# A change to a kernel

A Trainium2 kernel in raw Bass. Each change is traced through the code before it is run; then its result is given, and at the end why.

## The inputs

The reference program's inputs, by name, type and shape:

~~~text
x: float32 [32, 56, 56, 256]
L0_conv_dw_kernel: float32 [3, 3, 1, 256]
L0_conv_dw_bias: float32 [256]
L0_conv_pw_kernel: float32 [1, 1, 256, 256]
L0_conv_pw_bias: float32 [256]
L0_conv_gamma: float32 [256]
L0_conv_beta: float32 [256]
L0_conv_moving_mean: float32 [256]
L0_conv_moving_var: float32 [256]
L1_conv_w1: float32 [512, 512]
L1_conv_b1: float32 [512]
L1_conv_w2: float32 [512]
L1_conv_b2: float32 []
L1_conv_w_y: float32 [256]
~~~

## The kernel

This version passes the check below. Parts that the changes do not touch are left out, as marked.

~~~python
import numpy as np
from contextlib import ExitStack
import concourse.bass as bass
from concourse import mybir
B, H, W, C = 32, 56, 56, 256
HID = 512
P = 128
CK = C // P
NB = 16
HALVES = B // NB
WI = P // NB
T = W // WI
COLS = W * NB
PADX = 2
RROW = (W + 2 * PADX) * NB
# ... lines 16 to 30 stand in the diff
OUT_OF_RANGE = B * H * W
def ring_point(r, i):
    if i < 0 or i >= max(1, 8 * r):
        return None
# ... lines 35 to 43 left out
        for level in range(STAGE_LEVELS * s, STAGE_LEVELS * (s + 1)):
            seq += [(level, g) for g in range(GROUPS - 1 - s, -1, -1)]
    return seq
def shape_tables():
# ... lines 48 to 52 left out
    coef = np.zeros((P, TILES * WIN), np.float32)
    wrap = np.zeros((P, LEVELS // BODY_LEVELS), np.float32)
    img = np.arange(B)
    for c, (level, g) in enumerate(tile_sequence()):
        for q in range(Q):
            r = RINGS - Q + 1 - Q * g + q
            rows = slice(B * q, B * (q + 1))
# ... lines 60 to 63 left out
            t = level + 1
            at = ring_point(r, t) if r >= 1 and g < GROUPS else None
            if at is None:
                continue
            y, x = at
            near = [where[p] for p in ((y - 1, x), (y + 1, x), (y, x - 1), (y, x + 1)) if p in where]
            before = [p for p in near if p < (r, t)]
# ... lines 71 to 83 stand in the diff
        side[:, j] = 1.0 / np.where(wi == edge, inner - 1, inner)
# ... lines 85 to 93 stand in the diff
            return ctx.enter_context(nc.sbuf_tensor(name, shape, dt))
        def sem(name):
            return ctx.enter_context(nc.semaphore(name))
        x_tok = sb("x_tok", [P, X_SLOTS, T * C])
        relu_rows = sb("relu_rows", [P, R_SLOTS, CK, RROW])
        dw_rows = sb("dw_rows", [P, D_SLOTS, CK, DROW])
        nsum = sb("nsum", [P, N_SLOTS, CK, COLS])
        gn_out = sb("gn_out", [P, O_SLOTS, T, 2 * C])
        ident = sb("ident", [P, P])
# ... lines 103 to 110 stand in the diff
        b2_col = sb("b2_col", [P, 1])
        side_sb = sb("side_sb", [P, 4])
        bias_rows = sb("bias_rows", [P, C + HID], bf16)
# ... lines 114 to 124 stand in the diff
        assert TILES * WIN + GROUPS * HIST * 2 <= R_SLOTS * CK * RROW
        dd = dw_rows[:, :, :, :].rearrange("p a b c -> p (a b c)")
        row_sb = dd[0:1, 0:TILES * Q].bitcast(i32)
        oo = gn_out[:, :, :, :].rearrange("p a b c -> p (a b c)")
        def part(n, k, size):
            at = part.at
# ... lines 131 to 142 stand in the diff
        o = 9 * C
        w1b = su[:, o:o + CK * HID].rearrange("p (k n) -> p k n", k=CK); o += CK * HID
        pw_t = su[:, o:o + CK * C].rearrange("p (k n) -> p k n", k=CK); o += CK * C
        dwb_b = su[:, o:o + CK * P].rearrange("p (k n) -> p k n", k=CK); o += CK * P
        cst_b = su[:, o:o + CK * P].rearrange("p (k n) -> p k n", k=CK); o += CK * P
# ... lines 148 to 153 stand in the diff
        psum = ctx.enter_context(nc.psum_tensor("psum", [P, 8, 512], f32))
        x_ps = psum[:, 0:2, :].rearrange("p a n -> p (a n)")
        cv_ps = psum[:, 2:4, :]
        CH = COLS // 2
        x_in = [sem(f"x_in{i}") for i in range(X_SLOTS)]
        wts_in = sem("wts_in")
        setup_pe, setup_v, setup_a, setup_p = sem("setup_pe"), sem("setup_v"), sem("setup_a"), sem("setup_p")
        x_transposed = sem("x_transposed")
        row_ready = sem("row_ready")
        centre_ready = sem("centre_ready")
        centre_read = sem("centre_read")
        conv_step = sem("conv_step")
        dw_ready = sem("dw_ready")
        nsum_ready = sem("nsum_ready")
        gn_ready = sem("gn_ready")
        gn_copied = sem("gn_copied")
# ... lines 170 to 190 stand in the diff
        out_rows = out.rearrange("b h w c -> (b h w) c")
        N_W = 17
        def row_steps(eng, step):
            with eng.Fori(0, HALVES) as h:
                for k in range(UNROLL):
                    step(h, k, k)
                with eng.Fori(1, H // UNROLL) as j:
                    for k in range(UNROLL):
                        step(h, j * UNROLL + k, UNROLL + k)
                for k in range(H, LAST_STEP + 1):
                    step(h, k, k)
        def levels(eng, tile):
            c0 = 1
# ... lines 204 to 217 stand in the diff
            bc = lambda a, n: a.partition_broadcast(P)
            loads = [
                (gam, bc(gamma, C)), (bet, bc(beta, C)), (mme, bc(mmean, C)), (mva, bc(mvar, C)),
# ... lines 221 to 227 stand in the diff
            for dst, src in loads:
                sp.dma_start(dst, src).then_inc(wts_in, 16)
            for k in range(CK):
                sp.dma_start(taps[:, k, :], dwk.rearrange("a b o (k p) -> k p (a b o)", p=P)[k],
                             allow_slow_non_contiguous=True).then_inc(wts_in, 16)
            sp.dma_start(dwb_c, dwb.rearrange("(k p) -> p k", p=P),
                         allow_slow_non_contiguous=True).then_inc(wts_in, 16)
            sp.wait_ge(setup_pe, 7)
            def step(h, k, kk):
                if kk < H:
# ... lines 238 to 245 stand in the diff
                             ).then_inc(stored[zz % O_SLOTS], 16)
            with sp.Fori(0, HALVES) as h:
                for k in range(UNROLL):
                    step(h, k, k)
                with sp.Fori(1, H // UNROLL) as j:
                    for k in range(UNROLL):
                        step(h, j * UNROLL + k, UNROLL + k)
                for k in range(H, LAST_STEP + 3):
                    step(h, k, k)
            for i in range(O_SLOTS):
                sp.wait_ge(stored[i], 16 + 16 * HALVES * (H // O_SLOTS))
            sp.dma_start(row_sb, load_row).then_inc(tabs_in, 16)
# ... lines 258 to 275 stand in the diff
            pool.memset(relu_rows[:, :, :, :], 0.0)
            pool.memset(dw_rows[:, :, :, :], 0.0)
            pool.memset(s_col[:, :], 0.0).then_inc(setup_p, 1)
            pool.wait_ge(setup_p, 2)
            pool.affine_select(out=ident[:, :], in_=ident[:, :], compare_op=ALU.not_equal, fill=1.0,
                               base=0, pattern=[[-1, P]], channel_multiplier=1).then_inc(setup_p, 1)
            for i in range(O_SLOTS):
# ... lines 283 to 313 stand in the diff
                act.sem_inc(stored[i], 16)
# ... lines 315 to 380 stand in the diff
            def link(ins):
                done[0] += 1
                ins.then_inc(setup_v, 1)
                dve.wait_ge(setup_v, done[0])
            dve.wait_ge(wts_in, 16 * (N_W + 1))
            link(dve.tensor_scalar(t0, mva, EPS, None, ALU.add))
# ... lines 387 to 408 left out
            link(dve.tensor_tensor(cst, cst, psum[:, 0, 0:C], ALU.add))
            assert done[0] == SETUP_CST
            dve.wait_ge(setup_pe, 2)
            link(dve.tensor_copy(pw_t[:, 0, :], psum[:, 1, 0:C]))
            link(dve.tensor_copy(pw_t[:, 1, :], psum[:, 1, C:2 * C]))
            link(dve.tensor_copy(cst_b, psum[:, 2, 0:C].rearrange("p (k n) -> p k n", k=CK)))
# ... lines 415 to 422 stand in the diff
            link(dve.tensor_copy(brow[:, 0:C], cst))
            link(dve.tensor_tensor(brow[:, C:C + HID], b1_r, psum[:, 7, :], ALU.add))
            for i, p in enumerate((0, 32, 64)):
                link(dve.tensor_copy(bias_rows[p:p + 1, :], brow[p:p + 1, :]))
                if i < 2:
                    for p2 in (0, 32, 64)[i + 1:]:
                        link(dve.tensor_copy(bias_rows[p2:p2 + 1, :], brow[p2:p2 + 1, :]))
                        link(dve.tensor_tensor(brow2[p2:p2 + 1, :], brow[p2:p2 + 1, :],
                                               bias_rows[p2:p2 + 1, :], ALU.subtract))
                        link(dve.tensor_copy(brow[p2:p2 + 1, :], brow2[p2:p2 + 1, :]))
            assert done[0] == SETUP_V
            dve.sem_inc(dw_ready, 1)
# ... lines 435 to 488 stand in the diff
                    step(h, k, k)
                first = half_ops(UNROLL)
                body = half_ops(2 * UNROLL) - first
                with dve.Fori(1, H // UNROLL) as j:
                    ops["n"] = h * HALF_OPS + (first - body) + j * body
                    for k in range(UNROLL):
                        step(h, j * UNROLL + k, UNROLL + k)
                ops["n"] = h * HALF_OPS + half_ops(H)
                for k in range(H, LAST_STEP + 1):
# ... lines 498 to 560 stand in the diff
            for k in range(CK):
                last = pe.matmul(psum[:, 0, 0:C], dwb_b[:, k, :], pw[:, k, :], start=k == 0, stop=k == CK - 1)
            last.then_inc(setup_pe, 1)
            pe.wait_ge(setup_v, SETUP_CST)
            for k in range(CK):
                for m in range(CK):
                    pe.transpose(psum[:, 1, C * m + P * k:C * m + P * (k + 1)], pw[:, k, P * m:P * (m + 1)], ident[:, :])
            for k in range(CK):
                pe.transpose(psum[:, 2, P * k:P * (k + 1)], cst[:, P * k:P * (k + 1)], ident[:, :])
                last = pe.transpose(psum[:, 2, C + P * k:C + P * (k + 1)], wy_row[:, P * k:P * (k + 1)], ident[:, :])
            last.then_inc(setup_pe, 1)
            pe.wait_ge(setup_v, SETUP_T)
            for k in range(CK):
                for m in range(CK):
                    last = pe.matmul(psum[:, 4 + k, :], pw_t[:, m, P * k:P * (k + 1)], w1b[:, m, :],
                                     start=m == 0, stop=m == CK - 1)
            last.then_inc(setup_pe, 1)
            for bank, lhs in ((6, wy_b), (7, cst_b)):
                for m in range(CK):
                    last = pe.matmul(psum[:, bank, :], lhs[:, m, :], w1b[:, m, :], start=m == 0, stop=m == CK - 1)
                last.then_inc(setup_pe, 1)
            pe.wait_ge(setup_v, SETUP_V)
# ... lines 583 to 589 stand in the diff
                pe.wait_ge(row_ready, 1 + h * (2 * H) + 2 * k + c)
                for t in range(T):
                    last = pe.transpose(x_ps[:, P * t:P * (t + 1)],
                                        x_tok[:, kk % X_SLOTS, t * C + c * P:t * C + (c + 1) * P], ident[:, :])
                last.then_inc(x_transposed, 1)
            def centre_taps(h, y, yy, c):
                pe.wait_ge(row_ready, 1 + h * (2 * H) + 2 * y + 2)
                pe.wait_ge(centre_read, 1 + h * (2 * H) + 2 * y + c)
                for half in range(2):
                    for kx in range(3):
                        at = 2 * kx * NB + half * CH
                        last = pe.matmul(cv_ps[:, half, 0:CH], diag[:, c, kx, :],
                                         relu_rows[:, yy % R_SLOTS, c, at:at + CH], start=kx == 0, stop=kx == 2)
                last.then_inc(centre_ready, 1)
            def to_tokens(h, z, zz, i):
                if i == 0:
                    pe.wait_ge(nsum_ready, h * H + z + 1)
                pe.wait_ge(gn_copied, 1 + h * (4 * H) + (4 * z + i - 1 if zz or i else 0))
                for t in range(2 * i, min(2 * i + 2, T)):
                    bank = 4 + 2 * (i % 2) + t % 2
                    pe.matmul(psum[:, bank, 0:C], pick[:, :], bias_rows[:, 0:C], start=True, stop=False)
                    for c in range(CK):
                        pe.matmul(psum[:, bank, 0:C], dw_rows[:, zz % D_SLOTS, c, NB + P * t:NB + P * (t + 1)],
                                  pw[:, c, :], start=False, stop=c == CK - 1)
                    for c in range(CK):
                        last = pe.transpose(psum[:, bank, C + P * c:C + P * (c + 1)],
# ... lines 616 to 676 stand in the diff
           "L1_conv_w1", "L1_conv_b1", "L1_conv_w2", "L1_conv_b2", "L1_conv_w_y"]
def kernel(**inputs):
    import concourse.bacc as bacc
# ... lines 680 to 685 left out
    for n, a in named:
        arrays[n] = a
        aps.append(nc.dram_tensor(n, a.shape, mybir.dt.from_np(a.dtype), kind="ExternalInput").ap())
# ... lines 689 to 693 left out
~~~

## The check

Each version is built for the chip and then run in the instruction-level simulator with its race detector on. The run must end, and the outputs must be finite and agree with the reference within bounds. A version can fail by a data race, a semaphore race, a deadlock, NaN or inf, wrong values, a read of memory that it has not written, or a refusal by the build. The simulator fills memory that was never written with NaN and refuses most reads of bytes that still belong to an earlier tile.

## Change 1, to the kernel above

~~~diff
--- before.py
+++ after.py
@@ -16,15 +16,17 @@
 DROW = (W + 2) * NB
 R_SLOTS, D_SLOTS, X_SLOTS, N_SLOTS, O_SLOTS = 8, 4, 2, 2, 2
 UNROLL = 8
-LAST_STEP = H + 4
+LAST_STEP = H + 5
 EPS = 1e-3
 RINGS = H // 2
 Q = P // B
 GROUPS = RINGS // Q
 LEVELS = 8 * RINGS
 STAGE_LEVELS = LEVELS // GROUPS
-BODY_LEVELS = 4
+BODY_LEVELS = 8
+U_SLOTS, TILE_SLOTS, OUT_SLOTS, AHEAD = 4, 8, 4, 2
 TILES = 1 + sum(STAGE_LEVELS * (GROUPS - s) for s in range(GROUPS))
+WRAP_LEVEL = 6
 WIN = 13
 PAD = 7
 HIST = PAD + LEVELS + 1
@@ -71,13 +73,14 @@
             for r2, i2 in before:
                 if t == 8 * r - 1 and i2 == 0:
                     assert before.count((r, 0)) == 1 and before.count((r - 1, 0)) == 1
-                    assert level % BODY_LEVELS == 2 and g == GROUPS - 1 - level // STAGE_LEVELS
+                    assert level % BODY_LEVELS == WRAP_LEVEL and g == GROUPS - 1 - level // STAGE_LEVELS
                     wrap[rows, level // BODY_LEVELS] = 1.0 / len(near)
                     continue
                 d = t - i2
                 assert (r2 == r and d == 1) or (r2 == r - 1 and 1 <= d <= 7)
                 col = WIN - 2 if r2 == r else WIN - 1 - 2 * (d - 1)
-                coef[rows, c * WIN + col] = 1.0 / len(near)
+                n = GROUPS - level // STAGE_LEVELS
+                coef[rows, (c - n + 1 + 2 * g) * WIN + col] = 1.0 / len(near)
     side = np.zeros((P, 4), np.float32)
     wi = np.arange(P) // NB
     for j, (edge, inner) in enumerate(((0, 4), (WI - 1, 4), (0, 3), (WI - 1, 3))):
@@ -85,9 +88,11 @@
     return load_row, store_row, coef, wrap, side
 def build(nc, x, dwk, dwb, pwk, pwb, gamma, beta, mmean, mvar, w1, b1, w2, b2, wy,
           load_row, store_row, coef, wrap, side, scratch, out):
-    f32, bf16, i32 = mybir.dt.float32, mybir.dt.bfloat16, mybir.dt.int32
+    f32, f32r = mybir.dt.float32, mybir.dt.float32r
+    bf16, i32 = mybir.dt.bfloat16, mybir.dt.int32
     ALU = mybir.AluOpType
     ACT = mybir.ActivationFunctionType
+    AX = mybir.AxisListType
     ctx = ExitStack()
     with ctx:
         def sb(name, shape, dt=f32):
@@ -103,8 +108,10 @@
         pw = sb("pw", [P, CK, C])
         taps = sb("taps", [P, CK, 9])
         diag = sb("diag", [P, CK, 3, P])
-        w1_g = sb("w1_g", [P, CK, HID])
-        w1_n = sb("w1_n", [P, CK, HID])
+        w1_hi = sb("w1_hi", [P, 2 * CK, HID], f32r)
+        w1_lo = sb("w1_lo", [P, 2 * CK, HID], f32r)
+        u_hi = sb("u_hi", [P, U_SLOTS, 2 * C], f32r)
+        u_lo = sb("u_lo", [P, U_SLOTS, 2 * C], f32r)
         v_row = sb("v_row", [P, HID])
         w2_row = sb("w2_row", [P, HID])
         wy_row = sb("wy_row", [P, C])
@@ -114,11 +121,11 @@
         pick = sb("pick", [P, P], bf16)
         store_idx = sb("store_idx", [P, TILES], i32)
         s_col = sb("s_col", [P, GROUPS])
-        y_col = sb("y_col", [P, 2])
+        y_lvl = sb("y_lvl", [P, 2, GROUPS])
         wrap_tmp = sb("wrap_tmp", [P, 1])
-        win_tmp = sb("win_tmp", [P, WIN])
+        win_tmp = sb("win_tmp", [P, GROUPS, WIN])
         wrap_sb = sb("wrap_sb", [P, LEVELS // BODY_LEVELS])
-        idx_col = sb("idx_col", [P, 4], i32)
+        idx_col = sb("idx_col", [P, OUT_SLOTS], i32)
         rr = relu_rows[:, :, :, :].rearrange("p a b c -> p (a b c)")
         coef_sb = rr[:, 0:TILES * WIN]
         hist = rr[:, TILES * WIN:TILES * WIN + GROUPS * HIST * 2].rearrange("p (g n) -> p g n", g=GROUPS)
@@ -131,12 +138,11 @@
             part.at += k * size
             return oo[:, at:at + k * size].rearrange("p (k n) -> p k n", k=k)
         part.at = 0
-        x_tile = part("x_tile", 4, 2 * C)
-        u_t = part("u_t", 2, 2 * C)
+        x_tile = part("x_tile", TILE_SLOTS, 2 * C)
         pre_s = part("pre_s", 2, HID)
         th = part("th", 2, HID)
-        o_tile = part("o_tile", 4, C)
-        prod = part("prod", 1, HID)
+        o_tile = part("o_tile", OUT_SLOTS, C)
+        prod = x_tok[:, 0, 0:HID]
         assert part.at <= O_SLOTS * T * 2 * C
         su = gn_out[:, :, :, :].rearrange("p a b c -> p (a b c)")
         gam, bet, mme, mva, pwb_r, inv, cst, t0, t1 = (su[:, C * i:C * (i + 1)] for i in range(9))
@@ -148,6 +154,7 @@
         wy_b = su[:, o:o + CK * P].rearrange("p (k n) -> p k n", k=CK); o += CK * P
         b1_r = su[:, o:o + HID]; o += HID
         dwb_c = su[:, o:o + CK]; o += CK
+        w1a = su[:, o:o + CK * HID].rearrange("p (k n) -> p k n", k=CK); o += CK * HID
         brow = x_tok[:, 0, 0:C + HID]
         brow2 = x_tok[:, 0, C + HID:2 * (C + HID)]
         assert o <= O_SLOTS * T * 2 * C
@@ -170,21 +177,23 @@
         stored = [sem(f"stored{i}") for i in range(O_SLOTS)]
         tabs_in = sem("tabs_in")
         hist_zero = sem("hist_zero")
-        tile_in = [sem(f"tile_in{i}") for i in range(4)]
+        tile_in = [sem(f"tile_in{i}") for i in range(TILE_SLOTS)]
         u_ready = sem("u_ready")
-        ut_ready = sem("ut_ready")
+        hi_ready = sem("hi_ready")
+        lo_ready = sem("lo_ready")
         pre_ready = sem("pre_ready")
         pres_ready = sem("pres_ready")
         th_ready = sem("th_ready")
         y_ready = sem("y_ready")
         hist_ready = sem("hist_ready")
+        win_ready = sem("win_ready")
         s_ready = sem("s_ready")
         wrap_step = sem("wrap_step")
         out_ready = sem("out_ready")
         idx_ready = sem("idx_ready")
         out_stored = sem("out_stored")
         pool_gate = sem("pool_gate")
-        tile_out = [sem(f"tile_out{i}") for i in range(4)]
+        tile_out = [sem(f"tile_out{i}") for i in range(OUT_SLOTS)]
         x_v = x.rearrange("b h (w t) c -> h b w (t c)", t=T)
         sc_rows = scratch.rearrange("h w b t n -> (h w b t) n")
         sc_v = scratch.rearrange("h w (b a) t n -> h (w b) a (t n)", a=HALVES)
@@ -204,14 +213,20 @@
             for s in range(GROUPS):
                 n = GROUPS - s
                 iters = STAGE_LEVELS // BODY_LEVELS
-                with eng.Fori(0, iters) as it:
+                def body(it):
                     for l in range(BODY_LEVELS):
                         for j in range(n):
-                            k = l * n + j
-                            tile(c0 + k + it * (BODY_LEVELS * n), c0 + k,
-                                 (c0 + k) // 4 + it * n, s * STAGE_LEVELS + it * BODY_LEVELS + l,
-                                 n, j, l, s * iters + it)
+                            cc = c0 + l * n + j
+                            tile(cc + it * (BODY_LEVELS * n), cc, it,
+                                 s * STAGE_LEVELS + it * BODY_LEVELS + l, n, j, l, s * iters + it)
+                last_stage = s == GROUPS - 1
+                with eng.Fori(0, iters - last_stage) as it:
+                    body(it)
+                if last_stage:
+                    body(iters - 1)
                 c0 += STAGE_LEVELS * n
+        def times(cc, it, n, slots):
+            return cc // slots + it * (BODY_LEVELS * n // slots)
         block = ctx.enter_context(nc.Block())
         @block.sync
         def _(sp):
@@ -221,7 +236,7 @@
                 (pwb_r, bc(pwb, C)), (wy_row[:, :], bc(wy, C)), (w2_row[:, :], bc(w2, HID)),
                 (b1_r, bc(b1, HID)), (b2_col[:, :], bc(b2, 1)),
                 (pw[:, :, :], pwk.rearrange("a b (k p) n -> p (a b k) n", p=P)),
-                (w1_g[:, :, :], w1[0:C, :].rearrange("(k p) n -> p k n", p=P)),
+                (w1a, w1[0:C, :].rearrange("(k p) n -> p k n", p=P)),
                 (w1b, w1[C:2 * C, :].rearrange("(k p) n -> p k n", p=P)),
                 (side_sb[:, :], side), (store_idx[:, :], store_row), (wrap_sb[:, :], wrap),
             ]
@@ -238,8 +253,8 @@
                     sp.wait_ge(x_transposed, 1 + h * (2 * H) + (2 * k - 2 if kk >= 2 else 0))
                     sp.dma_start(x_tok[:, kk % X_SLOTS, :],
                                  x_v[k, bass.ds(h, NB, HALVES), :, :]).then_inc(x_in[kk % X_SLOTS], 16)
-                if kk >= 7:
-                    store(h, k - 7, kk - 7)
+                if kk >= 8:
+                    store(h, k - 8, kk - 8)
             def store(h, z, zz):
                 sp.wait_ge(gn_copied, 1 + h * (4 * H) + 4 * z + 4)
                 sp.dma_start(sc_v[z, :, h, :], gn_out[:, zz % O_SLOTS, :, :].rearrange("p t n -> p (t n)")
@@ -258,18 +273,18 @@
             sp.dma_start(coef_sb, coef).then_inc(tabs_in, 16)
             sp.wait_ge(tabs_in, 32)
             regs = [sp.alloc_register(f"row{q}") for q in range(Q)]
-            def load(c, cc, per_slot, *_):
+            def load(c, cc, *_):
                 sp.load(regs, row_sb[0:1, bass.ds(c * Q, Q)])
                 sp.wait_ge(out_ready, c + 1)
                 for q in range(Q):
                     row = sp.snap(regs[q], min_val=0, max_val=(H * WI - 1) * B * T + T - 1)
-                    sp.dma_start(x_tile[B * q:B * (q + 1), cc % 4, :],
-                                 sc_rows[bass.ds(row, B, T), :]).then_inc(tile_in[cc % 4], 16)
-            load(0, 0, 0)
+                    sp.dma_start(x_tile[B * q:B * (q + 1), cc % TILE_SLOTS, :],
+                                 sc_rows[bass.ds(row, B, T), :]).then_inc(tile_in[cc % TILE_SLOTS], 16)
+            load(0, 0)
             levels(sp, load)
         @block.gpsimd
         def _(pool):
-            pool.sem_inc(out_stored, 4)
+            pool.sem_inc(out_stored, OUT_SLOTS)
             pool.memset(ident[:, :], 0.0).then_inc(setup_p, 1)
             pool.memset(pick[:, :], 0.0)
             pool.memset(bias_rows[:, :], 0.0)
@@ -283,31 +298,30 @@
                 pool.wait_ge(stored[i], 16 + 16 * HALVES * (H // O_SLOTS))
             pool.memset(hist, 0.0).then_inc(hist_zero, 1)
             pool.wait_ge(wts_in, 16 * (N_W + 1))
-            def store(c, cc, per_slot, *_):
+            def store(c, cc, it, level, n, *_):
+                slot = cc % OUT_SLOTS
                 pool.wait_ge(out_stored, c + 1)
                 pool.sem_inc(pool_gate, 1)
-                pool.tensor_copy(idx_col[:, cc % 4:cc % 4 + 1], store_idx[:, bass.ds(c, 1)]).then_inc(idx_ready, 1)
+                pool.tensor_copy(idx_col[:, slot:slot + 1], store_idx[:, bass.ds(c, 1)]).then_inc(idx_ready, 1)
                 pool.wait_ge(idx_ready, c + 1)
                 pool.sem_inc(pool_gate, 1)
-                pool.wait_ge(out_ready, 4 + c + 1)
+                pool.wait_ge(out_ready, TILE_SLOTS + c + 1)
                 pool.sem_inc(pool_gate, 1)
-                pool.indirect_dma_start(out_rows, bass.IndirectOffsetOnAxis(idx_col[:, cc % 4:cc % 4 + 1], 0),
-                                        o_tile[:, cc % 4, :], None, bounds_check=OUT_OF_RANGE - 1,
-                                        oob_is_err=False).then_inc(tile_out[cc % 4], 16)
+                pool.indirect_dma_start(out_rows, bass.IndirectOffsetOnAxis(idx_col[:, slot:slot + 1], 0),
+                                        o_tile[:, slot, :], None, bounds_check=OUT_OF_RANGE - 1,
+                                        oob_is_err=False).then_inc(tile_out[slot], 16)
                 if cc:
-                    before = per_slot if cc % 4 else per_slot - 1
-                    pool.wait_ge(tile_out[(cc - 1) % 4], 16 * (before + 1))
+                    pool.wait_ge(tile_out[(cc - 1) % OUT_SLOTS], 16 * (times(cc - 1, it, n, OUT_SLOTS) + 1))
                     pool.sem_inc(out_stored, 1)
-            store(0, 0, 0)
+            store(0, 0, 0, 0, 0)
             levels(pool, store)
-            for i in range(4):
-                pool.wait_ge(tile_out[i], 16 * len(range(i, TILES, 4)))
+            for i in range(OUT_SLOTS):
+                pool.wait_ge(tile_out[i], 16 * len(range(i, TILES, OUT_SLOTS)))
         @block.scalar
         def _(act):
             act.wait_ge(setup_v, 1)
             act.activation(t1, t0, ACT.Sqrt).then_inc(setup_a, 1)
             act.sem_inc(row_ready, 1)
-            act.sem_inc(ut_ready, 2)
             act.sem_inc(th_ready, 2)
             act.sem_inc(gn_copied, 1)
             for i in range(O_SLOTS):
@@ -315,66 +329,58 @@
             act.wait_ge(setup_p, 3)
             act.wait_ge(setup_pe, 7)
             act.wait_ge(setup_v, SETUP_V)
+            def relu(h, k, kk, c):
+                act.wait_ge(x_transposed, 1 + h * (2 * H) + 2 * k + c + 1)
+                if c == 0:
+                    act.wait_ge(dw_ready, 1 + h * H + (k - 5 if kk >= 6 else 0))
+                act.activation(relu_rows[:, kk % R_SLOTS, c, PADX * NB:PADX * NB + COLS].rearrange(
+                                   "p (w t b) -> p t b w", t=T, b=NB),
+                               x_ps[:, 0:COLS].rearrange("p (t b w) -> p t b w", b=NB, w=WI),
+                               ACT.Relu).then_inc(row_ready, 1)
+            def copy_out(h, z, zz, i):
+                edge = zz in (0, H - 1)
+                tiles = range(2 * i, min(2 * i + 2, T))
+                act.wait_ge(gn_ready, 1 + h * (4 * H) + 4 * z + i + 1)
+                if i == 0:
+                    act.wait_ge(stored[zz % O_SLOTS], 16 + h * (8 * H) + 8 * (z - zz % 2))
+                bank = 4 + 2 * (i % 2)
+                act.activation(gn_out[:, zz % O_SLOTS, tiles[0]:tiles[-1] + 1, 0:C],
+                               psum[:, bank:bank + len(tiles), 0:C], ACT.Copy)
+                inner = [t for t in tiles if t not in (0, T - 1)]
+                for t in tiles:
+                    if t in (0, T - 1):
+                        col = (2 if edge else 0) + (t == T - 1)
+                        last = act.activation(gn_out[:, zz % O_SLOTS, t, C:2 * C],
+                                              psum[:, bank + t % 2, C:2 * C], ACT.Copy,
+                                              scale=side_sb[:, col:col + 1])
+                if inner:
+                    b0 = bank + inner[0] % 2
+                    last = act.activation(gn_out[:, zz % O_SLOTS, inner[0]:inner[-1] + 1, C:2 * C],
+                                          psum[:, b0:b0 + len(inner), C:2 * C], ACT.Copy,
+                                          scale=1.0 / (3 if edge else 4))
+                last.then_inc(gn_copied, 1)
             def step(h, k, kk):
-                if kk < H:
-                    for c in range(CK):
-                        act.wait_ge(x_transposed, 1 + h * (2 * H) + 2 * k + c + 1)
-                        if c == 0:
-                            act.wait_ge(dw_ready, 1 + h * H + (k - 5 if kk >= 6 else 0))
-                        act.activation(relu_rows[:, kk % R_SLOTS, c, PADX * NB:PADX * NB + COLS].rearrange(
-                                           "p (w t b) -> p t b w", t=T, b=NB),
-                                       x_ps[:, 0:COLS].rearrange("p (t b w) -> p t b w", b=NB, w=WI),
-                                       ACT.Relu).then_inc(row_ready, 1)
-                z, zz = k - 5, kk - 5
-                if 0 <= zz < H:
-                    edge = zz in (0, H - 1)
-                    for i in range(4):
-                        tiles = range(2 * i, min(2 * i + 2, T))
-                        act.wait_ge(gn_ready, 1 + h * (4 * H) + 4 * z + i + 1)
-                        if i == 0:
-                            act.wait_ge(stored[zz % O_SLOTS], 16 + h * (8 * H) + 8 * (z - zz % 2))
-                        bank = 4 + 2 * (i % 2)
-                        act.activation(gn_out[:, zz % O_SLOTS, tiles[0]:tiles[-1] + 1, 0:C],
-                                       psum[:, bank:bank + len(tiles), 0:C], ACT.Copy)
-                        inner = [t for t in tiles if t not in (0, T - 1)]
-                        for t in tiles:
-                            if t in (0, T - 1):
-                                col = (2 if edge else 0) + (t == T - 1)
-                                last = act.activation(gn_out[:, zz % O_SLOTS, t, C:2 * C],
-                                                      psum[:, bank + t % 2, C:2 * C], ACT.Copy,
-                                                      scale=side_sb[:, col:col + 1])
-                        if inner:
-                            b0 = bank + inner[0] % 2
-                            last = act.activation(gn_out[:, zz % O_SLOTS, inner[0]:inner[-1] + 1, C:2 * C],
-                                                  psum[:, b0:b0 + len(inner), C:2 * C], ACT.Copy,
-                                                  scale=1.0 / (3 if edge else 4))
-                        last.then_inc(gn_copied, 1)
+                for c in range(CK):
+                    if kk < H:
+                        relu(h, k, kk, c)
+                    if 0 <= kk - 6 < H:
+                        copy_out(h, k - 6, kk - 6, 2 * c)
+                        copy_out(h, k - 6, kk - 6, 2 * c + 1)
             row_steps(act, step)
-            def copy_u(c, cc):
+            def high_part(c, cc):
                 act.wait_ge(u_ready, c + 1)
                 act.wait_ge(pre_ready, c + 1)
-                act.activation(u_t[:, cc % 2, :], psum[:, cc % 2, :], ACT.Copy).then_inc(ut_ready, 1)
-            def tile(c, cc, *_, ahead=2):
-                if ahead:
-                    copy_u(c + ahead, cc + ahead)
+                act.activation(u_hi[:, cc % U_SLOTS, :], psum[:, cc % 4, :], ACT.Copy).then_inc(hi_ready, 1)
+            def tile(c, cc, *_):
+                if not isinstance(c, int) or c + AHEAD < TILES:
+                    high_part(c + AHEAD, cc + AHEAD)
                 act.wait_ge(pres_ready, 4 + c + 1)
                 act.wait_ge(y_ready, c + 1)
                 act.activation(th[:, cc % 2, :], pre_s[:, cc % 2, :], ACT.Tanh).then_inc(th_ready, 1)
-            copy_u(0, 0)
-            copy_u(1, 1)
+            for c in range(AHEAD):
+                high_part(c, c)
             tile(0, 0)
-            c0 = 1
-            for s in range(GROUPS):
-                n = GROUPS - s
-                per, iters = BODY_LEVELS * n, STAGE_LEVELS // BODY_LEVELS
-                last_stage = s == GROUPS - 1
-                with act.Fori(0, iters - last_stage) as it:
-                    for k in range(per):
-                        tile(c0 + k + it * per, c0 + k)
-                if last_stage:
-                    for k in range(TILES - per, TILES):
-                        tile(k, k, ahead=2 if k + 2 < TILES else 0)
-                c0 += STAGE_LEVELS * n
+            levels(act, tile)
         @block.vector
         def _(dve):
             done = [0]
@@ -415,8 +421,10 @@
             link(dve.tensor_copy(wy_b, psum[:, 2, C:2 * C].rearrange("p (k n) -> p k n", k=CK)))
             assert done[0] == SETUP_T
             dve.wait_ge(setup_pe, 3)
-            for k in range(CK):
-                link(dve.tensor_copy(w1_n[:, k, :], psum[:, 4 + k, :]))
+            for k in range(2 * CK):
+                w = w1a[:, k, :] if k < CK else psum[:, 2 + k, :]
+                link(dve.tensor_copy(w1_hi[:, k, :], w))
+                link(dve.tensor_tensor(w1_lo[:, k, :], w, w1_hi[:, k, :].bitcast(f32), ALU.subtract))
             dve.wait_ge(setup_pe, 4)
             link(dve.tensor_copy(v_row[:, :], psum[:, 6, :]))
             dve.wait_ge(setup_pe, 5)
@@ -435,54 +443,72 @@
             dve.sem_inc(centre_read, 1)
             dve.sem_inc(pres_ready, 4)
             dve.sem_inc(y_ready, 2)
-            dve.sem_inc(s_ready, GROUPS)
-            dve.sem_inc(out_ready, 4)
+            dve.sem_inc(s_ready, 1)
+            dve.sem_inc(lo_ready, 4)
+            dve.sem_inc(out_ready, TILE_SLOTS)
             ops = {"n": 0}
             HALF_OPS = half_ops()
             def chain(ins):
                 ops["n"] = ops["n"] + 1
                 ins.then_inc(conv_step, 1)
                 return ops["n"]
+            def conv_chain(h, y, yy, c):
+                dst = dw_rows[:, yy % D_SLOTS, c, NB:NB + COLS]
+                steps = []
+                for ky in (0, 2):
+                    if not 0 <= yy + 2 * (ky - 1) < H:
+                        continue
+                    for kx in range(3):
+                        src = relu_rows[:, (yy + 2 * (ky - 1)) % R_SLOTS, c, 2 * kx * NB:2 * kx * NB + COLS]
+                        w = taps[:, c, 3 * ky + kx:3 * ky + kx + 1]
+                        steps.append((src, w))
+                def one(i, src, w):
+                    if i == 0:
+                        dve.wait_ge(centre_ready, h * (2 * H) + 2 * y + c + 1)
+                        return dve.scalar_tensor_tensor(
+                            out=dst.rearrange("p (a n) -> p a n", a=2),
+                            in0=src.rearrange("p (a n) -> p a n", a=2), scalar=w,
+                            in1=cv_ps[:, :, 0:CH], op0=ALU.mult, op1=ALU.add)
+                    return dve.scalar_tensor_tensor(out=dst, in0=src, scalar=w, in1=dst, op0=ALU.mult, op1=ALU.add)
+                for i, (src, w) in enumerate(steps):
+                    n = chain(one(i, src, w))
+                    yield
+                    dve.wait_ge(conv_step, n)
+                    if i == 0:
+                        dve.sem_inc(centre_read, 1)
+            def sum_chain(h, z, zz):
+                dst = nsum[:, zz % N_SLOTS, :, :]
+                dve.wait_ge(gn_ready, 1 + h * (4 * H) + (4 * (z - 1) if zz >= 2 else 0))
+                mid = dw_rows[:, zz % D_SLOTS, :, :]
+                n = chain(dve.tensor_tensor(dst, mid[:, :, 0:COLS], mid[:, :, 2 * NB:2 * NB + COLS], ALU.add))
+                for dz in (-1, 1):
+                    if 0 <= zz + dz < H:
+                        yield
+                        dve.wait_ge(conv_step, n)
+                        n = chain(dve.tensor_tensor(dst, dst, dw_rows[:, (zz + dz) % D_SLOTS, :, NB:NB + COLS], ALU.add))
+                yield
+                dve.wait_ge(conv_step, n)
+                dve.sem_inc(nsum_ready, 1)
             def step(h, k, kk):
-                y, yy = k - 3, kk - 3
+                y, yy, z, zz = k - 3, kk - 3, k - 5, kk - 5
+                first, second = [], []
                 if 0 <= yy < H:
-                    kys = [ky for ky in (0, 2) if 0 <= yy + 2 * (ky - 1) < H]
-                    for c in range(CK):
-                        dst = dw_rows[:, yy % D_SLOTS, c, NB:NB + COLS]
-                        def src(ky, kx):
-                            r = (yy + 2 * (ky - 1)) % R_SLOTS
-                            return relu_rows[:, r, c, 2 * kx * NB:2 * kx * NB + COLS]
-                        rows = [(ky, kx) for ky in kys for kx in range(3)]
-                        for i, (ky, kx) in enumerate(rows):
-                            w = taps[:, c, 3 * ky + kx:3 * ky + kx + 1]
-                            if i == 0:
-                                dve.wait_ge(centre_ready, h * (2 * H) + 2 * y + c + 1)
-                                if c == 0:
-                                    dve.wait_ge(row_ready, 1 + h * (2 * H) + (2 * y + 6 if yy + 2 < H else 2 * H))
-                                    dve.wait_ge(gn_ready, 1 + h * (4 * H) + (4 * (y - 3) if yy >= 4 else 0))
-                                n = chain(dve.scalar_tensor_tensor(
-                                    out=dst.rearrange("p (a n) -> p a n", a=2),
-                                    in0=src(ky, kx).rearrange("p (a n) -> p a n", a=2), scalar=w,
-                                    in1=cv_ps[:, :, 0:CH], op0=ALU.mult, op1=ALU.add))
-                                dve.wait_ge(conv_step, n)
-                                dve.sem_inc(centre_read, 1)
-                            else:
-                                n = chain(dve.scalar_tensor_tensor(out=dst, in0=src(ky, kx), scalar=w, in1=dst,
-                                                                   op0=ALU.mult, op1=ALU.add))
-                                dve.wait_ge(conv_step, n)
+                    dve.wait_ge(row_ready, 1 + h * (2 * H) + (2 * y + 6 if yy + 2 < H else 2 * H))
+                    dve.wait_ge(gn_ready, 1 + h * (4 * H) + (4 * (y - 3) if yy >= 4 else 0))
+                    first.append(conv_chain(h, y, yy, 0))
+                if 0 <= zz < H:
+                    second.append(sum_chain(h, z, zz))
+                if 0 <= yy < H:
+                    second.append(conv_chain(h, y, yy, 1))
+                while first or second:
+                    for queue in (first, second):
+                        while queue:
+                            if next(queue[0], queue) is queue:
+                                queue.pop(0)
+                                continue
+                            break
+                if 0 <= yy < H:
                     dve.sem_inc(dw_ready, 1)
-                z, zz = k - 4, kk - 4
-                if 0 <= zz < H:
-                    dst = nsum[:, zz % N_SLOTS, :, :]
-                    dve.wait_ge(gn_ready, 1 + h * (4 * H) + (4 * (z - 1) if zz >= 2 else 0))
-                    mid = dw_rows[:, zz % D_SLOTS, :, :]
-                    last = dve.tensor_tensor(dst, mid[:, :, 0:COLS], mid[:, :, 2 * NB:2 * NB + COLS], ALU.add)
-                    for dz in (-1, 1):
-                        if 0 <= zz + dz < H:
-                            dve.wait_ge(conv_step, chain(last))
-                            last = dve.tensor_tensor(dst, dst, dw_rows[:, (zz + dz) % D_SLOTS, :, NB:NB + COLS], ALU.add)
-                    dve.wait_ge(conv_step, chain(last))
-                    dve.sem_inc(nsum_ready, 1)
             with dve.Fori(0, HALVES) as h:
                 ops["n"] = h * HALF_OPS
                 for k in range(UNROLL):
@@ -498,63 +524,81 @@
                     step(h, k, k)
             dve.wait_ge(tabs_in, 32)
             dve.wait_ge(hist_zero, 1)
-            def add_s(c, cc, n, j):
-                dve.wait_ge(pre_ready, 2 + c + 1)
+            def low_part(c, cc):
+                dve.wait_ge(hi_ready, c + 1)
+                slot = cc % U_SLOTS
+                dve.tensor_tensor(u_lo[:, slot, :], psum[:, cc % 4, :], u_hi[:, slot, :].bitcast(f32),
+                                  ALU.subtract).then_inc(lo_ready, 1)
+            def add_s(c, cc, level, g):
+                dve.wait_ge(pre_ready, 4 + c + 1)
                 dve.wait_ge(th_ready, c + 1)
-                dve.wait_ge(s_ready, GROUPS + c - n)
-                g = n - 1 - j
+                dve.wait_ge(s_ready, level + 1)
                 dve.scalar_tensor_tensor(out=pre_s[:, cc % 2, :], in0=v_row[:, :], scalar=s_col[:, g:g + 1],
                                          in1=psum[:, 4 + cc % 4, :], op0=ALU.mult,
                                          op1=ALU.add).then_inc(pres_ready, 1)
-            def finish(c, cc, per_slot, level, n, j, l, body):
-                g = n - 1 - j if n else GROUPS
-                y = y_col[:, cc % 2:cc % 2 + 1]
+            def dot(c, cc, y):
                 dve.wait_ge(th_ready, 2 + c + 1)
-                dve.tensor_tensor_reduce(out=prod[:, 0, :], in0=th[:, cc % 2, :], in1=w2_row[:, :], scale=1.0,
+                dve.tensor_tensor_reduce(out=prod, in0=th[:, cc % 2, :], in1=w2_row[:, :], scale=1.0,
                                          scalar=b2_col[:, 0:1], op0=ALU.mult, op1=ALU.add,
                                          accum_out=y).then_inc(y_ready, 1)
+            def finish(c, cc, y):
+                dve.wait_ge(y_ready, 2 + c + 1)
+                dve.wait_ge(out_stored, c + 1)
+                dve.scalar_tensor_tensor(out=o_tile[:, cc % OUT_SLOTS, :], in0=wy_row[:, :], scalar=y,
+                                         in1=x_tile[:, cc % TILE_SLOTS, 0:C], op0=ALU.mult,
+                                         op1=ALU.add).then_inc(out_ready, 1)
+            def next_s(c, level, n, l, body, ys):
                 dve.wait_ge(y_ready, 2 + c + 1)
                 own = (level + PAD) * 2
-                inner = own + 1
-                if n:
-                    dve.tensor_copy(hist[:, g, bass.ds(own, 1)], y)
-                    for q in range(1, Q):
-                        last = dve.tensor_copy(hist[B * q:B * (q + 1), g, bass.ds(inner, 1)],
-                                               y_col[B * (q - 1):B * q, cc % 2:cc % 2 + 1])
-                if g > 0:
-                    last = dve.tensor_copy(hist[0:B, g - 1, bass.ds(inner, 1)],
-                                           y_col[B * (Q - 1):P, cc % 2:cc % 2 + 1])
+                dve.tensor_copy(hist[:, 0:n, bass.ds(own, 1)], ys[:, 0:n].rearrange("p (g o) -> p g o", o=1))
+                for q in range(Q):
+                    src = ys[B * ((q - 1) % Q):B * ((q - 1) % Q + 1), (q == 0):n]
+                    if q or n > 1:
+                        last = dve.tensor_copy(hist[B * q:B * (q + 1), 0:n - (q == 0), bass.ds(own + 1, 1)],
+                                               src.rearrange("p (g o) -> p g o", o=1))
                 last.then_inc(hist_ready, 1)
-                if n:
-                    dve.wait_ge(hist_ready, c + 1)
-                    dve.scalar_tensor_tensor(out=win_tmp[:, :], in0=hist[:, g, bass.ds(level * 2 + 3, WIN)],
-                                             scalar=1.0, in1=coef_sb[:, bass.ds(c * WIN, WIN)], op0=ALU.mult,
-                                             op1=ALU.mult, accum_out=s_col[:, g:g + 1]).then_inc(s_ready, 1)
-                    if l == 2 and j == 0:
-                        dve.wait_ge(s_ready, GROUPS + c)
-                        dve.tensor_tensor(wrap_tmp[:, :], hist[:, g, 2 * PAD:2 * PAD + 1],
-                                          hist[:, g, 2 * PAD + 1:2 * PAD + 2], ALU.add).then_inc(wrap_step, 1)
-                        dve.wait_ge(wrap_step, 2 * body + 1)
-                        dve.scalar_tensor_tensor(out=s_col[:, g:g + 1], in0=wrap_tmp[:, :],
-                                                 scalar=wrap_sb[:, bass.ds(body, 1)], in1=s_col[:, g:g + 1],
-                                                 op0=ALU.mult, op1=ALU.add).then_inc(wrap_step, 1)
-                        dve.wait_ge(wrap_step, 2 * body + 2)
-                dve.wait_ge(out_stored, c + 1)
-                dve.scalar_tensor_tensor(out=o_tile[:, cc % 4, :], in0=wy_row[:, :], scalar=y,
-                                         in1=x_tile[:, cc % 4, 0:C], op0=ALU.mult,
-                                         op1=ALU.add).then_inc(out_ready, 1)
-            add_s(0, 0, 1, 0)
-            finish(0, 0, 0, 0, 0, 0, 0, 0)
-            waiting = []
-            def tile(*a):
-                c, cc, per_slot, level, n, j, l, body = a
-                add_s(c, cc, n, j)
+                dve.wait_ge(hist_ready, level + 2)
+                first = c - (n - 1)
+                dve.tensor_tensor(win_tmp[:, 0:n, :], hist[:, 0:n, bass.ds(level * 2 + 3, WIN)],
+                                  coef_sb[:, bass.ds(first * WIN, n * WIN)].rearrange("p (g w) -> p g w", g=n),
+                                  ALU.mult).then_inc(win_ready, 1)
+                dve.wait_ge(win_ready, level + 1)
+                dve.tensor_reduce(s_col[:, 0:n], win_tmp[:, 0:n, :], axis=AX.X, op=ALU.add).then_inc(s_ready, 1)
+                if l == WRAP_LEVEL:
+                    g = n - 1
+                    dve.tensor_tensor(wrap_tmp[:, :], hist[:, g, 2 * PAD:2 * PAD + 1],
+                                      hist[:, g, 2 * PAD + 1:2 * PAD + 2], ALU.add).then_inc(wrap_step, 1)
+                    dve.wait_ge(s_ready, level + 2)
+                    dve.wait_ge(wrap_step, 2 * body + 1)
+                    dve.scalar_tensor_tensor(out=s_col[:, g:g + 1], in0=wrap_tmp[:, :],
+                                             scalar=wrap_sb[:, bass.ds(body, 1)], in1=s_col[:, g:g + 1],
+                                             op0=ALU.mult, op1=ALU.add).then_inc(wrap_step, 1)
+                    dve.wait_ge(wrap_step, 2 * body + 2)
+            def y_of(level, g):
+                return y_lvl[:, level % 2, g:g + 1]
+            for c in range(AHEAD):
+                low_part(c, c)
+            centre_y = y_of(1, 0)
+            add_s(0, 0, 0, 0)
+            low_part(AHEAD, AHEAD)
+            dot(0, 0, centre_y)
+            dve.wait_ge(y_ready, 2 + 1)
+            dve.tensor_copy(hist[0:B, GROUPS - 1, 2 * PAD + 1:2 * PAD + 2],
+                            y_lvl[B * (Q - 1):P, 1, 0:1]).then_inc(hist_ready, 1)
+            before = [centre_y]
+            def tile(c, cc, it, level, n, j, l, body):
+                g = n - 1 - j
+                add_s(c, cc, level, g)
+                if not isinstance(c, int) or c + AHEAD < TILES:
+                    low_part(c + AHEAD, cc + AHEAD)
                 if j:
-                    finish(*waiting.pop())
-                waiting.append(a)
+                    dot(c - 1, cc - 1, y_of(l, g + 1))
+                finish(c - 1, cc - 1, y_of(l, g + 1) if j else y_of(l - 1, 0))
                 if j == n - 1:
-                    finish(*waiting.pop())
+                    dot(c, cc, y_of(l, 0))
+                    next_s(c, level, n, l, body, y_lvl[:, l % 2, 0:GROUPS])
             levels(dve, tile)
+            finish(TILES - 1, TILES - 1, y_of(BODY_LEVELS - 1, 0))
         @block.tensor
         def _(pe):
             pe.wait_ge(setup_v, SETUP_DIAG)
@@ -583,7 +627,7 @@
             pe.sem_inc(setup_pe, 2)
             pe.sem_inc(x_transposed, 1)
             pe.sem_inc(gn_ready, 1)
-            pe.sem_inc(pre_ready, 2)
+            pe.sem_inc(pre_ready, 4)
             def transpose_row(h, k, kk, c):
                 if c == 0:
                     pe.wait_ge(x_in[kk % X_SLOTS], h * (8 * H) + 8 * (k - kk % 2) + 16)
@@ -616,61 +660,56 @@
                                             nsum[:, zz % N_SLOTS, c, P * t:P * (t + 1)], ident[:, :])
                 last.then_inc(gn_ready, 1)
             def step(h, k, kk):
-                y, yy, z, zz = k - 3, kk - 3, k - 5, kk - 5
+                y, yy, z, zz = k - 3, kk - 3, k - 6, kk - 6
                 for c in range(CK):
-                    if 0 <= yy < H:
-                        centre_taps(h, y, yy, c)
+                    if 0 <= yy < H and c == 0:
+                        centre_taps(h, y, yy, 0)
                     if kk < H:
                         transpose_row(h, k, kk, c)
+                    if 0 <= yy < H and c == 0:
+                        centre_taps(h, y, yy, 1)
                     if 0 <= zz < H:
                         to_tokens(h, z, zz, 2 * c)
                         to_tokens(h, z, zz, 2 * c + 1)
             row_steps(pe, step)
-            def transpose_tile(c, cc, per_slot):
-                pe.wait_ge(tile_in[cc % 4], 16 * Q * (per_slot + 1))
-                pe.wait_ge(ut_ready, c + 1)
+            def transpose_tile(c, cc, it, n):
+                slot = cc % TILE_SLOTS
+                pe.wait_ge(tile_in[slot], 16 * Q * (times(cc, it, n, TILE_SLOTS) + 1))
+                pe.wait_ge(lo_ready, c + 1)
                 for k in range(4):
-                    last = pe.transpose(psum[:, cc % 2, P * k:P * (k + 1)], x_tile[:, cc % 4, P * k:P * (k + 1)], ident[:, :])
+                    last = pe.transpose(psum[:, cc % 4, P * k:P * (k + 1)], x_tile[:, slot, P * k:P * (k + 1)], ident[:, :])
                 last.then_inc(u_ready, 1)
             def hidden(c, cc):
-                pe.wait_ge(ut_ready, 2 + c + 1)
+                pe.wait_ge(lo_ready, 4 + c + 1)
                 pe.wait_ge(pres_ready, c + 1)
                 bank = psum[:, 4 + cc % 4, :]
                 pe.matmul(bank, pick[:, :], bias_rows[:, C:C + HID], start=True, stop=False)
-                for k in range(4):
-                    w = (w1_g if k < CK else w1_n)[:, k % CK, :]
-                    last = pe.matmul(bank, u_t[:, cc % 2, P * k:P * (k + 1)], w, start=False, stop=k == 3)
+                for k in range(2 * CK):
+                    hi = u_hi[:, cc % U_SLOTS, P * k:P * (k + 1)]
+                    lo = u_lo[:, cc % U_SLOTS, P * k:P * (k + 1)]
+                    pe.matmul(bank, hi, w1_hi[:, k, :], start=False, stop=False)
+                    pe.matmul(bank, hi, w1_lo[:, k, :], start=False, stop=False)
+                    last = pe.matmul(bank, lo, w1_hi[:, k, :], start=False, stop=k == 2 * CK - 1)
                 last.then_inc(pre_ready, 1)
-            transpose_tile(0, 0, 0)
-            transpose_tile(1, 1, 0)
-            hidden(0, 0)
-            c0 = 1
-            for s in range(GROUPS):
-                n = GROUPS - s
-                per, iters = BODY_LEVELS * n, STAGE_LEVELS // BODY_LEVELS
-                last_stage = s == GROUPS - 1
-                with pe.Fori(0, iters - last_stage) as it:
-                    for k in range(per):
-                        cc = c0 + k
-                        transpose_tile(cc + 1 + it * per, cc + 1, (cc + 1) // 4 + it * n)
-                        hidden(cc + it * per, cc)
-                if last_stage:
-                    for cc in range(TILES - per, TILES):
-                        if cc + 1 < TILES:
-                            transpose_tile(cc + 1, cc + 1, (cc + 1) // 4)
-                        hidden(cc, cc)
-                c0 += STAGE_LEVELS * n
+            def tile(c, cc, it, level, n, *_):
+                if not isinstance(c, int) or c + AHEAD < TILES:
+                    transpose_tile(c + AHEAD, cc + AHEAD, it, n)
+                hidden(c, cc)
+            for c in range(AHEAD):
+                transpose_tile(c, c, 0, 0)
+            tile(0, 0, 0, 0, 0)
+            levels(pe, tile)
 SETUP_DIAG = 1 + 6 + CK + 3 + 1 + CK + 3
 SETUP_CST = SETUP_DIAG + 3 * CK + 1
 SETUP_T = SETUP_CST + 4
-SETUP_V = SETUP_T + CK + 1 + 2 + (1 + 6) + (1 + 3) + 1
+SETUP_V = SETUP_T + 4 * CK + 1 + 2 + (1 + 6) + (1 + 3) + 1
 def half_ops(steps=LAST_STEP + 1):
     n = 0
     for k in range(steps):
         if 0 <= k - 3 < H:
             n += CK * 3 * sum(0 <= k - 3 + d < H for d in (-2, 2))
-        if 0 <= k - 4 < H:
-            n += 1 + sum(0 <= k - 4 + d < H for d in (-1, 1))
+        if 0 <= k - 5 < H:
+            n += 1 + sum(0 <= k - 5 + d < H for d in (-1, 1))
     return n
 _INPUTS = ["x", "L0_conv_dw_kernel", "L0_conv_dw_bias", "L0_conv_pw_kernel", "L0_conv_pw_bias",
            "L0_conv_gamma", "L0_conv_beta", "L0_conv_moving_mean", "L0_conv_moving_var",
~~~

### Trace

1. Hunks in order.
- Constants: `LAST_STEP` becomes H + 5 and `BODY_LEVELS` 8; slot counts and `WRAP_LEVEL` are new.
- Tables: `coef` columns are reordered within a level.
- Buffers: `w1_hi`, `w1_lo`, `u_hi`, `u_lo` in f32r; `y_lvl`, a wider `win_tmp`, eight `x_tile` slots, `prod` in `x_tok`, `w1a` in the setup area.
- Semaphores: `hi_ready`, `lo_ready`, `win_ready`; resized `tile_in`.
- `levels` peels the last body; `times` gives slot counts.
- SP: stores lag by 8; loads use eight slots. Pool: store slots.
- ACT: relu and copy-out interleave; `high_part` is new.
- DVE: hi/lo weights, conv chains as generators, per-level `next_s`.
- PE: centre taps around the transpose, z = k - 6, three f32r products per chunk.
- `SETUP_V` and `half_ops` counts.

2. Space. H = W = 56, T = 7, COLS = 896, RROW = 960, GROUPS = 7, TILES = 1 + 32·28 = 897. Largest buffers in bytes per partition: relu_rows 61440, dw_rows 29696, gn_out 28672, x_tok and nsum 14336 each, new f32r tensors 32768. With the small ones the sum is about 198000, against roughly 208 KiB (212992), which the Trainium skill's SBUF page gives as usable. The aliased area: 4096 + 1024 + 1024 + 1024 = 7168 elements, exactly 2·7·512. The setup area ends at 6146. Both asserts hold.

3. Setup counts. The new loop has four trips with two `link` calls each, eight in all, matching `4 * CK`. For k = 2, 3 it reads `psum[:, 2 + k, :]`, banks 4 and 5, written before `setup_pe` 3. `w1a` is loaded under `wts_in`. No gap here.

4. Row phase, counts first. PE and ACT take z = k - 6, up to 61 - 6 = 55; DVE sums take z = k - 5; SP stores reach k = 63, z = 55. The dw slot of y = k - 3 was last used by row k - 7; `gn_ready` at 4(y - 3) covers its tokens, and the sum z = k - 6 that read it ran in the step before. The sum z = k - 5 reads rows k - 6 to k - 4, none in that slot.

5. DVE conv order. Does the interleaving keep the handshake on the centre-tap banks? The PE side is unchanged: `pe.wait_ge(centre_read, 1 + h * (2 * H) + 2 * y + c)` precedes the matmuls into `cv_ps`, and `last.then_inc(centre_ready, 1)` ends them. There is one `cv_ps` (banks 2 and 3), so c = 1 must wait for the DVE to have read c = 0.
In `conv_chain` the first trip runs `dve.wait_ge(centre_ready, h * (2 * H) + 2 * y + c + 1)`, the operation, then `yield`, and only after resumption `dve.wait_ge(conv_step, n)` and `dve.sem_inc(centre_read, 1)`.

6. A middle trip, k = 10. `first` = [conv c0], `second` = [sum z = 5, conv c1]. Round one emits conv c0 operation 0, then the first sum operation. Round two resumes conv c0, which emits the wait and the `centre_read` increment. The sum takes three operations, so conv c1 starts in round four, after the increment. This trip is in order.

7. The first conv trip, h = 0, k = 3. yy = 0, zz = -2, so `if 0 <= zz < H` is false and `second` holds only conv c1. The `while first or second` loop goes as follows:
- queue `first`: `next` emits wait `centre_ready` ≥ 1 and operation 0 of c0, then yields None; this is not the sentinel, so `break`.
- queue `second`: `next` starts conv c1 at once and emits `dve.wait_ge(centre_ready, 0 + 0 + 1 + 1)`, that is 2.
- Only in the next round would c0 emit its `conv_step` wait and `dve.sem_inc(centre_read, 1)`.
So the DVE stream holds "wait centre_ready ≥ 2" ahead of the increment that takes `centre_read` from 1 to 2.

8. PE at step 3. `centre_taps(h, 0, 0, 0)` needs `centre_read` ≥ 1, met by the initial `dve.sem_inc(centre_read, 1)`. It raises `centre_ready` to 1. After `transpose_row(3, 0)` comes `centre_taps(..., 1)`, which waits for `centre_read` ≥ 1 + 0 + 0 + 1 = 2. Could anything else raise it? In the printed lines `centre_read` is incremented only by the initial DVE line and by `conv_chain`. Could anything else raise `centre_ready`? Only `centre_taps`. The DVE waits for `centre_ready` 2, which PE gives after `centre_read` 2, which the DVE gives after that same wait. Each stream executes its waits in program order, so the cycle is closed on every schedule. Trip k = 4 (zz = -1) has the same shape.

9. Does an earlier wait change this? The DVE first needs `row_ready` ≥ 1 + 6 = 7: relu of rows 0 to 2, which ACT produces in its steps 0 to 2, with no copy-out before kk = 6. PE transposes those rows before step 3. Both engines reach the cycle.

10. Remaining places, briefly. In the second phase, `lo_ready` starts at 4 and releases bank cc % 4 after `low_part(c - 4)`; `pre_ready` starts at 4 and releases the `u_hi` slot after `hidden(c - 4)`; `out_ready` starts at 8 for eight `x_tile` slots. Bodies of 8n tiles keep cc % 8 aligned, and `times` adds n per trip. `hist_ready` is 1 after the centre and level + 2 after each level; `s_ready` likewise runs from 1. `dot` for c - 2 precedes the tanh that reuses its `th` slot. These close.
For n = 1, `src` with q = 0 is an empty slice 1:1 built but not used; the lines do not show whether the builder objects, so nothing rests on it.

11. Weighing. Steps 7 and 8 give a circular wait between DVE and PE in the third step of the row loop, before any output and on every schedule; the empty slice is only a possibility. The forecast is that the version fails by a deadlock.

Verdict before the run: it deadlocks (chance of passing: 4 in 100).

### Result

The version deadlocked.

~~~text
DeadlockException: Deadlock detected!
simulate(): machine quiescent with 31 timeline(s) still parked — deadlock:
  Core 0: PE waits for DVE, DVE waits for PE.
  The program has branches, so an instruction said to be still to come may never run.
  Core 0: PE is stuck at I-24670 (Matmult, kernel.py:645): centre_read (Sem110) is 1 and must be >= 2. DVE I-16715 (EventSemaphore, just before kernel.py:472) would add 1, but comes 2 instructions after I-16709, where DVE is stuck; 31 more instructions 
~~~

## Trying a fix

Steps 7 and 8 found it: PE's Matmult waits for `centre_read` (Sem110) >= 2, at 1; DVE's I-16715 would add 1 but follows stuck I-16709 (message cut). A repair must start c1 after c0's release when no sum separates them; queue choice keeps other trips interleaved.

~~~diff
--- before.py
+++ after.py
@@ -500,5 +500,5 @@
                     second.append(sum_chain(h, z, zz))
                 if 0 <= yy < H:
-                    second.append(conv_chain(h, y, yy, 1))
+                    (second or first).append(conv_chain(h, y, yy, 1))
                 while first or second:
                     for queue in (first, second):
~~~

At k = 3 and 4 both conv chains now share `first`, so c0 increments `centre_read` before c1 waits. From k = 5 the sum has at least two operations and still holds c1 back. Operation counts, waits and buffers stay unchanged. The remaining risk is a second fault that the deadlock hid, in the `f32r` products or the per-level phase; their printed counts close, so a pass is likely. Chance of passing: 85 in 100.

The patched version passed the check.

The run confirms that c1 no longer waits before c0's release, and that the later phases pass once the row loop completes; the patched version was not run on a chip. The patch cures the fault. In trips k = 3 and 4 of each half it orders more than needed: all of c0 precedes c1, giving up their overlap. Moving c0's release ahead of its first `yield` in `conv_chain` is another place to mend.

## Why change 1 failed

The rule comes from the code: an increment that stands behind a wait in one engine's stream never runs if that wait depends on it.

The old loop put the increment right after c0's first operation, before any wait of c1. In steps with a sum, the sum's rounds delay c1 until c0 has been resumed.

A chip would hang too: the Trainium skill's page on debugging hangs lists an unsatisfiable set of semaphore waits as a cause.

The trace in hindsight. The forecast was right, by the real cause. Step 7 decided it, and step 8 closed the cycle.

Step 5, "The PE side is unchanged", is false: only the body of `centre_taps` is; the c = 1 call, which already stood before `transpose_row` for c = 1, moved ahead of the `to_tokens` calls for i = 0 and 1. Step 11, "in the third step of the row loop", is false: k = 3 is the fourth step, counted from k = 0.

The failing version was built and reached the simulator with the empty 1:1 slice for n = 1 in it, which settles step 10's doubt; the patched version keeps the slice and passes. Step 8's trip k = 4 was never reached in the failing run. Step 10's "`times` adds n per trip" holds for the eight `x_tile` slots; for the four output slots it adds 2n.

To carry over. When straight-line code is turned into interleaved generators on one engine, write out the emitted order for the first trips, where a queue lacks its usual filler, and check that no wait precedes an increment on which the other engine's answer to that wait depends.
